# A change to a kernel

A Trainium2 kernel in raw Bass. Each change is traced through the code before it is run; then its result is given, and at the end why.

## The inputs

From the reference program:

~~~python
kernel_name = 'mk_dlrm_tower_d1_rec_r8_26dc84'
~~~

The reference program's inputs, by name, type and shape:

~~~text
dense_ctx: float32 [512, 16]
ids: int32 [512, 26]
tbl_0: float32 [125000, 32]
tbl_1: float32 [1250, 32]
tbl_2: float32 [12500, 32]
tbl_3: float32 [125000, 32]
tbl_4: float32 [125000, 32]
tbl_5: float32 [12500, 32]
tbl_6: float32 [12500, 32]
tbl_7: float32 [125000, 32]
tbl_8: float32 [12500, 32]
tbl_9: float32 [125000, 32]
tbl_10: float32 [12500, 32]
tbl_11: float32 [125000, 32]
tbl_12: float32 [125000, 32]
tbl_13: float32 [1250, 32]
tbl_14: float32 [1000, 32]
tbl_15: float32 [1250, 32]
tbl_16: float32 [12500, 32]
tbl_17: float32 [12500, 32]
tbl_18: float32 [1250, 32]
tbl_19: float32 [1250, 32]
tbl_20: float32 [1000, 32]
tbl_21: float32 [1000, 32]
tbl_22: float32 [1000, 32]
tbl_23: float32 [1250, 32]
tbl_24: float32 [1250, 32]
tbl_25: float32 [1250, 32]
W_top1: float32 [272, 512]
b_top1: float32 [512]
W_top2: float32 [512, 256]
b_top2: float32 [256]
W_top3: float32 [256, 1]
L0_rec_W1: float32 [128, 26, 26]
L0_rec_b1: float32 [128]
L0_rec_W2: float32 [128, 128, 26]
L0_rec_b2: float32 [128]
~~~

## The kernel

This version passes the check below.

~~~python
import concourse.bass as bass
from concourse import mybir
from contextlib import ExitStack
B, F, K, H = 512, 26, 32, 128
P = 128
TILES = B // P
Q = P // K
CH = P // Q
NA, NB = 14, 12
HA, HB = NA // 2, NB // 2
ONE = F
NF = F + 1
WA, WB = 3, 2
SA, SB = WA + 1, WB + 1
QA, QB = HA * SA, HB * SB + HB // 2
IA, IB = 2 * QA, 2 * QB
PA = IA + HA * HA
PBO = IB + 1 + HB * HB
GUEST = PBO + IB + 1
B_ONE = 96
RB = B_ONE + NB
CROSS = PA + PBO
PAIRS = CROSS + NB * NA
PK = 64
XA, XB = HA + WA, HB + WB
EB = 2 * XA
EW = EB + 2 * XB
COL_ONE, COL_B = NA, NA + 1
GT = 3
GX = NB - GT
V1_COLS = ((0, PA), (PA, PBO + GT * NA), (CROSS + GT * NA, GX * NA))
D_IN, M1, M2 = 16, 512, 256
EG = 4
NE = CH // EG
PARTS = ((0, 4), (4, 12), (16, 16))
LOOKED = (20, 21)
NL, CUTS = len(LOOKED), 3
VP, VS = 125, 8
REST = B - P
BY_ACT = 2
BD_B = 2 * Q - BY_ACT
L1_TAKEN_AT = 1
BANK = 512
def pair_columns():
    half_a = [(x, (x + s - WA) % HA) for s in range(SA) for x in range(HA)]
    half_b = [(x, (x + s) % HB) for s in range(SB) for x in range(HB)] + [(x, x + SB) for x in range(HB // 2)]
    shifted = lambda pairs, f: [(x + f, y + f) for x, y in pairs]
    across = lambda f, n: [(f + x, f + n + y) for x in range(n) for y in range(n)]
    a = half_a + shifted(half_a, HA) + across(0, HA)
    b = shifted(half_b, NA) + shifted(half_b, NA + HB) + [(ONE, ONE)] + across(NA, HB)
    return a + b + [(a, NA + b) for b in range(NB) for a in range(NA)]
def build(nc, ids, tables, ids_looked, row_of, w1_xy, w1_yx, w2, b2, dense, wt1, bt1, wt2, bt2, wt3, ident_in, out):
    fp32, i32, fp16, bf16 = mybir.dt.float32, mybir.dt.int32, mybir.dt.float16, mybir.dt.bfloat16
    ALU, ACT = mybir.AluOpType, mybir.ActivationFunctionType
    ctx = ExitStack()
    with ctx:
        def sb(name, shape, dt=fp32):
            return ctx.enter_context(nc.sbuf_tensor(name, shape, dt))
        def sem(name):
            return ctx.enter_context(nc.semaphore(name))
        idx = sb("idx", [P, TILES, F], i32)
        rows = sb("rows", [P, F, K])
        ex = sb("ex", [P, CH, EW])
        bd = sb("bd", [P, CH, Q, NF])
        prod = sb("prod", [P, CH, PA + RB])
        TA = sb("TA", [PA, 1 + NB, P])
        TB = sb("TB", [GUEST, NA + 1, P])
        PTA = sb("PTA", [PK + IA, HA, P])
        inner = sb("inner", [IB + 1, NB, P])
        b_one = sb("b_one", [NB, NA, P])
        gram = sb("gram", [GX * NA, P])
        w1a = sb("w1a", [H, PAIRS])
        w1b = sb("w1b", [H, PAIRS])
        w1s = sb("w1s", [H, PAIRS])
        w2s = sb("w2s", [H, F, H])
        Fw = sb("Fw", [H, F, CROSS])
        Fa = sb("Fa", [H, 2 * XA, NB, 2 * XA])
        Fb = sb("Fb", [H, 2 * XB, 2 * XB, NA])
        Fa1 = sb("Fa1", [H, XA, XA, HA])
        Fa2 = sb("Fa2", [H, XA, HA, XA])
        Fb1 = sb("Fb1", [H, XB, XB, HB])
        Fb2 = sb("Fb2", [H, XB, HB, XB])
        wPA = sb("wPA", [PK + IA, HA, H])
        w_inner = sb("w_inner", [IB + 1, NB, H])
        v1 = sb("v1", [P, 3, H])
        ident = sb("identity", [P, P])
        lids = sb("looked_ids", [VP, NL, REST], i32)
        lids16 = sb("looked_ids_fp16", [VP, NL, REST], fp16)
        row_no = sb("row_no", [VP, VS])
        tab = sb("tab", [VP, NL, VS, K])
        rest = sb("tab_rest", [VP, NL, VS, K])
        cuts = sb("tab_parts", [VP, NL, VS, CUTS, K], bf16)
        hot = sb("one_hot", [VP, NL, VS, REST], bf16)
        looked = sb("looked", [P, TILES, NL, K])
        b2s = sb("b2s", [H, 1])
        b2k = sb("b2k", [H, 1])
        den = sb("den", [D_IN, B])
        t1 = sb("t1", [P, 3, M1])
        t2 = sb("t2", [P, M1 // P, M2])
        t3 = sb("t3", [P, M2 // P])
        c1 = sb("c1", [P, M1 // P])
        c2 = sb("c2", [P, M2 // P])
        Y = sb("Y", [1, B])
        def in_place_of(tensor, start, shape):
            axes = "abcd"[:len(tensor.shape) - 1]
            flat = tensor[0:shape[0]].rearrange(f"p {' '.join(axes)} -> p ({' '.join(axes)})")
            return flat[:, start:start + shape[1] * shape[2]].rearrange("p (x y) -> p x y", y=shape[2])
        wA = in_place_of(Fa, 0, [PA, NB, H])
        wB = in_place_of(Fa, NB * H, [GUEST, NA, H])
        hd = in_place_of(w2s, 0, [P, M1 // P, B])
        h1 = in_place_of(Fb, 0, [P, M1 // P, P])
        h2 = in_place_of(Fb, M1, [P, M2 // P, P])
        Z = in_place_of(Fb, M1 + M2, [P, 2, P])
        scrap = sb("scrap", [1, 1])
        ps = [ctx.enter_context(nc.psum_tensor(f"ps{i}", [P, BANK], fp32)) for i in range(8)]
        psA, psB = ps[0:2], ps[2:4]
        psZ = ps[5], ps[4]
        psH1, psH2 = ps[6:8]
        psY = psH2[0:1, M2:M2 + P]
        psV = ps[3]
        psL = lambda t: (ps[7] if t < 3 else ps[5])[:, (t - 1) % 2 * NL * CUTS * K:((t - 1) % 2 + 1) * NL * CUTS * K]
        ids_in, pairs_in, ident_in_sb = sem("ids_in"), sem("pairs_in"), sem("identity_in")
        W2_CUTS = ((NA, NA + 4), (NA + 4, F), (0, NA // 2), (NA // 2, NA))
        w2_in = [sem(f"w2_part{n}_in") for n in range(len(W2_CUTS))]
        top_in = sem("top_in")
        lids_in, row_no_in, tab_in, lids_ready = sem("looked_ids_in"), sem("row_numbers_in"), sem("looked_tables_in"), sem("looked_ids_ready")
        part_cut, rest_left, hot_ready = sem("table_part_cut"), sem("table_rest_left"), sem("one_hot_ready")
        looked_done, looked_kept, looked_placed = sem("looked_up_in_psum"), sem("looked_up_in_sbuf"), sem("looked_up_placed")
        a_rows, b_rows = sem("a_rows_gathered"), [sem("b1_rows_gathered"), sem("b2_rows_gathered")]
        a_taken, b_taken = sem("a_rows_transposed"), [sem("b1_rows_transposed"), sem("b2_rows_transposed")]
        b2_in, b2_ready = sem("b2_in"), sem("b2_ready")
        cleared, ones_set, gap_set = sem("cleared"), sem("ones_set"), sem("gaps_set")
        w1_sum, w1_ready = sem("w1_summed"), sem("w1_ready")
        f_done = sem("f_in_psum")
        f_kept = [sem("f_in_sbuf_by_act"), sem("f_in_sbuf_by_dve")]
        tr_done = sem("transposed_in_psum")
        tr_kept = [sem("transposed_in_sbuf_by_act"), sem("transposed_in_sbuf_by_dve")]
        v_done, v_kept = sem("z1_weights_in_psum"), sem("z1_weights_in_sbuf")
        a_wrapped, b_wrapped = sem("a_fields_repeated"), sem("b_fields_repeated")
        bd_a, bd_b = sem("a_fields_in_block_diagonal"), sem("b_fields_in_block_diagonal_by_dve")
        bd_act = sem("b2_fields_in_block_diagonal_by_act")
        a_prods, b1_prods, b_prods = sem("a_products_ready"), sem("b1_products_ready"), sem("b_products_ready")
        hd_done, hd_kept, h1_sum = sem("dense_part_in_psum"), sem("dense_part_in_sbuf"), sem("h1_summed")
        a_mom_done, b_mom_done = sem("a_moments_in_psum"), sem("b_moments_in_psum")
        a_mom_kept, b_mom_kept = sem("a_moments_in_sbuf"), sem("b_moments_in_sbuf")
        a1_a2_copies, fa_wrapped, fold_copies, fold_step = sem("a1_a2_copies"), sem("fa_j_repeated"), sem("fold_copies"), sem("fold_step")
        inner_folded, mixed_folded = sem("inner_weights_folded"), sem("mixed_weights_folded")
        gram_in, guests_in, w_guests_in = sem("gram_in"), sem("guests_in"), sem("guest_weights_in")
        z_done, z_kept = sem("z_in_psum"), sem("z_in_sbuf")
        h1_done, h1_kept = sem("h1_in_psum"), sem("h1_in_sbuf")
        h1_kept_act = sem("last_h1_in_sbuf_by_act")
        h2_done, h2_kept = sem("h2_in_psum"), sem("h2_in_sbuf")
        y_done, y_kept = sem("y_in_psum"), sem("y_in_sbuf")
        out_done = sem("out_written")
        by_dve = [n % 2 == 1 and n < 14 for n in range(F)]
        taken = lambda n: sum(d == by_dve[n] for d in by_dve[:n + 1])
        f_order = list(range(NA, F)) + list(range(NA))
        def in_banks(slots):
            return [slots[i:i + 4] for i in range(0, len(slots), 4)]
        early = in_banks([("PB", j) for j in range(NA, F)]) + in_banks([("PA", j) for j in range(NA)])
        late = in_banks([("A", j) for j in range(NA, F)]) + in_banks([("B", j) for j in range(NA)])
        banks = early + late
        bank_of = [4 + n % 4 for n in range(len(early))] + [7, 6, 5, 0, 1, 2, 3]
        weights_by_dve = [n >= len(early) and (n - len(early)) % 2 == 1 for n in range(len(banks))]
        weights_taken = lambda n: sum(d == weights_by_dve[n] for d in weights_by_dve[:n + 1])
        block = ctx.enter_context(nc.Block())
        def view(tensor, start, steps):
            base = tensor[:]
            return bass.AP(base.tensor, base.offset + start, [list(base.ap[0])] + ([[s, n] for s, n in steps if n > 1] or [[1, 1]]))
        def diagonal_a(copy, q):
            part = slice(q * K, (q + 1) * K)
            src = ex[part, :, 0:2 * XA].rearrange("p c (u f) -> p c u f", u=2)[:, :, :, WA:]
            return copy(bd[part, :, q, 0:NA].rearrange("p c (u f) -> p c u f", u=2), src)
        def diagonal_b(copy, q, u):
            part, e0, col = slice(q * K, (q + 1) * K), EB + u * XB, COL_B + u * HB
            return copy(bd[part, :, q, col:col + HB], ex[part, :, e0:e0 + HB])
        def take_f(copy, n):
            j, bank = f_order[n], ps[n % 8]
            copy(Fw[:, j, :], bank[:, 0:CROSS])
            if j < NA:
                mixed = bank[:, CROSS:PAIRS].rearrange("h (b u a) -> h b u a", b=NB, u=2)
                to = Fa[:, j // HA * XA + WA + j % HA].rearrange("h b (u a) -> h b u a", u=2)
                copy(to[:, :, :, 0:WA], mixed[:, :, :, HA - WA:])
                return copy(to[:, :, :, WA:], mixed)
            j -= NA
            mixed = bank[:, CROSS:PAIRS].rearrange("h (u b a) -> h u b a", u=2, a=NA)
            to = Fb[:, j // HB * XB + j % HB].rearrange("h (u b) a -> h u b a", u=2)
            copy(to[:, :, HB:, :], mixed[:, :, 0:WB, :])
            return copy(to[:, :, 0:HB, :], mixed)
        def take_moments(copy, kind, k):
            def put(dst, rows, start, n, col, row=0):
                src = (psA if kind == "A" else psB)[k % 2][row:row + rows, 0:EG * Q * NF]
                return copy(dst[start:start + rows].rearrange("p j (q c) -> p c q j", q=Q)[:, k * EG:(k + 1) * EG],
                            src.rearrange("p (c q j) -> p c q j", c=EG, q=Q)[:, :, :, col:col + n])
            if kind == "A":
                put(TA, PA, 0, 1 + NB, COL_ONE)
                put(PTA, IA, 0, HA, 0)
                return put(PTA, IA, PK, HA, HA)
            put(inner, IB + 1, 0, NB, COL_B)
            put(TB, PBO, 0, NA + 1, 0)
            return put(b_one, NB, 0, NA, 0, B_ONE)
        def take_weights(copy, n):
            src = ps[bank_of[n]][:].rearrange("p (s h) -> p s h", h=H)
            runs = []
            for s, (kind, j) in enumerate(banks[n]):
                if kind == "A":
                    place = (wA, 0, PA, j - NA)
                elif kind == "B":
                    place = (wB, 0, PBO, j)
                elif kind == "PA":
                    place = (wPA, j // HA * PK, IA, j % HA)
                else:
                    place = (w_inner, 0, IB + 1, j - NA)
                if runs and runs[-1][1][:3] == place[:3]:
                    runs[-1][2] += 1
                else:
                    runs.append([s, place, 1])
            for s, (dst, start, rows, at), count in runs:
                i = copy(dst[start:start + rows, at:at + count, :], src[0:rows, s:s + count, :])
            return i
        by_half = lambda t: t[:].rearrange("h (u j) b a -> h u j (b a)", u=2)
        @block.sync
        def _(sp):
            sp.dma_start(idx[:], ids.rearrange("(t p) f -> p t f", p=P)).then_inc(ids_in, 16)
            for n, (lo, hi) in enumerate(W2_CUTS):
                sp.dma_start(w2s[:, lo:hi, :], w2[:, lo:hi, :]).then_inc(w2_in[n], 16)
                if n == 0:
                    sp.dma_start(lids[:], ids_looked[:, P:B].partition_broadcast(VP)).then_inc(lids_in, 16)
                    sp.dma_start(row_no[:], row_of).then_inc(row_no_in, 16)
            for l, f in enumerate(LOOKED):
                sp.dma_start(tab[:, l], tables[f].rearrange("(p v) k -> p v k", p=VP)).then_inc(tab_in, 16)
            sp.dma_start(t1[:, 0:2, :], wt1[0:2 * P, :].rearrange("(s p) n -> p s n", p=P)).then_inc(top_in, 16)
            sp.dma_start(t1[0:D_IN, 2, :], wt1[2 * P:2 * P + D_IN, :]).then_inc(top_in, 16)
            sp.dma_start(t2[:], wt2.rearrange("(s p) n -> p s n", p=P)).then_inc(top_in, 16)
            sp.dma_start(t3[:], wt3).then_inc(top_in, 16)
            sp.dma_start(c1[:], bt1).then_inc(top_in, 16)
            sp.dma_start(c2[:], bt2).then_inc(top_in, 16)
            sp.dma_start(den[:], dense).then_inc(top_in, 16)
            sp.wait_ge(tr_kept[0], len(early))
            sp.wait_ge(mixed_folded, 2)
            sp.dma_start(wB[PBO:GUEST, 0:NB, :], w_inner[:]).then_inc(w_guests_in, 16)
            with sp.Fori(NE, NE * TILES + 1, NE) as count:
                sp.wait_ge(b_mom_kept, count)
                sp.wait_ge(z_kept, count)
                sp.dma_start(TB[PBO:GUEST, 0:NB, :], inner[:]).then_inc(guests_in, 16)
                sp.dma_start(TB[PBO:PBO + GT * NA, NA, :], b_one[0:GT]).then_inc(gram_in, 16)
                sp.dma_start(gram[:], b_one[GT:NB]).then_inc(gram_in, 16)
            sp.wait_ge(y_kept, TILES)
            sp.dma_start(out, Y[:]).then_inc(out_done, 16)
            sp.wait_ge(out_done, 16)
        @block.gpsimd
        def _(pool):
            nc.gpsimd.memset(PTA[32:PK], 0.0).then_inc(gap_set, 1)
            pool.wait_ge(ids_in, 16)
            for t in range(TILES):
                for f in range(F):
                    if t > 0 and f in LOOKED:
                        continue
                    if t > 0 and f == 0:
                        pool.wait_ge(a_taken, t)
                    if t > 0 and f in (NA, max(LOOKED) + 1):
                        pool.wait_ge(b_taken[(f - NA) // HB], t)
                    nc.gpsimd.indirect_dma_start(
                        rows[:, f, :], None, tables[f],
                        bass.IndirectOffsetOnAxis(ap=idx[:, t, f:f + 1], axis=0),
                    ).then_inc(a_rows if f < NA else b_rows[(f - NA) // HB], 16)
        @block.vector
        def _(dve):
            nc.vector.memset(bd[:], 0.0).then_inc(cleared, 1)
            dve.wait_ge(pairs_in, 32)
            nc.vector.tensor_tensor(w1s[:], w1a[:], w1b[:], ALU.add).then_inc(w1_sum, 1)
            dve.wait_ge(w1_sum, 1)
            for c, step, n in ((WA * HA, QA, HA), (PA, QB, HB), (PA + IB, 1, 1)):
                for_both = [(step, 2), (1, n)] if n > 1 else [(1, 1)]
                nc.vector.tensor_copy(view(w1s, c, for_both), view(w1a, c, for_both)).then_inc(w1_ready, 1)
            nc.vector.memset(prod[:, :, PA + IB:PA + IB + 1], 1.0).then_inc(ones_set, 1)
            dve.wait_ge(cleared, 1)
            for q in range(Q):
                nc.vector.memset(bd[q * K:(q + 1) * K, :, q, COL_ONE:COL_ONE + 1], 1.0).then_inc(ones_set, 1)
            nc.vector.memset(wPA[32:PK], 0.0).then_inc(ones_set, 1)
            nc.vector.memset(prod[:, :, PA + PBO:PA + B_ONE], 0.0).then_inc(ones_set, 1)
            def one_hot(steps):
                for n in steps:
                    if n == 0:
                        dve.wait_ge(row_no_in, 16)
                        dve.wait_ge(lids_ready, 1)
                    l, v = divmod(n, VS)
                    nc.vector.tensor_scalar(hot[:, l, v, :], lids16[:, l, :], row_no[:, v:v + 1], None,
                                            ALU.is_equal).then_inc(hot_ready, 1)
            def table_rest(n):
                dve.wait_ge(part_cut, n + 1)
                if n > 0:
                    dve.wait_ge(rest_left, n)
                nc.vector.tensor_tensor(rest[:], (rest if n else tab)[:], cuts[:, :, :, n, :],
                                        ALU.subtract).then_inc(rest_left, 1)
            hot_steps = {3: range(0, 6), 5: range(6, 10), 7: range(10, 13), 11: range(13, 16)}
            for n in range(F):
                if by_dve[n]:
                    one_hot(hot_steps.get(n, ()))
                    if n in (9, 13):
                        table_rest(n // 4 - 2)
                    dve.wait_ge(f_done, n + 1)
                    take_f(nc.vector.tensor_copy, n).then_inc(f_kept[1], 1)
            dve.wait_ge(b2_in, 16)
            nc.vector.tensor_scalar(b2k[:], b2s[:], float(K), None, ALU.mult).then_inc(b2_ready, 1)
            def circle(c0, chunks, col, e0, wrap, shifts, n):
                return nc.vector.tensor_tensor(
                    view(prod, c0 * (PA + RB) + col, [(PA + RB, chunks), (n, shifts), (1, n)]),
                    view(ex, c0 * EW + e0, [(EW, chunks), (0, shifts), (1, n)]),
                    view(ex, c0 * EW + e0 - wrap, [(EW, chunks), (1, shifts), (1, n)]), ALU.mult)
            def across(c0, chunks, col, e0, e1, n):
                return nc.vector.tensor_tensor(
                    view(prod, c0 * (PA + RB) + col, [(PA + RB, chunks), (n, n), (1, n)]),
                    view(ex, c0 * EW + e0, [(EW, chunks), (1, n), (0, n)]),
                    view(ex, c0 * EW + e1, [(EW, chunks), (0, n), (1, n)]), ALU.mult)
            def halves(lo, hi, width):
                first = 0 if width == XA else EB
                return ex[:, :, first:first + 2 * width].rearrange("p c (u f) -> p c u f", u=2)[:, :, :, lo:hi]
            def arrive_a(t):
                dve.wait_ge(a_rows, 16 * NA * t + 16 * NA)
                for u in range(2):
                    i = nc.vector.transpose(ex[:, :, u * XA + WA:(u + 1) * XA].rearrange("p c f -> p f c"),
                                            rows[:, u * HA:(u + 1) * HA, :])
                i.then_inc(a_taken, 1)
            def part_a(t, used):
                dve.wait_ge(a_taken, t + 1)
                nc.vector.tensor_copy(halves(0, WA, XA), halves(HA, XA, XA)).then_inc(a_wrapped, 1)
                if used is not None:
                    dve.wait_ge(b_mom_done, used)
                for q in range(Q):
                    diagonal_a(nc.vector.tensor_copy, q).then_inc(bd_a, 1)
                across(0, CH, IA, WA, XA + WA, HA)
                dve.wait_ge(a_wrapped, t + 1)
                for u in range(2):
                    i = circle(0, CH, u * QA, u * XA + WA, WA, SA, HA)
                i.then_inc(a_prods, 1)
            def arrive_b(u, t):
                e0 = EB + u * XB
                if u == 0:
                    dve.wait_ge(b_rows[0], 16 * HB * t + 16 * HB)
                else:
                    dve.wait_ge(b_rows[1], 16 * (HB - NL) * t + 16 * HB)
                nc.vector.transpose(ex[:, :, e0:e0 + HB].rearrange("p c f -> p f c"),
                                    rows[:, NA + u * HB:NA + (u + 1) * HB, :]).then_inc(b_taken[u], 1)
                dve.wait_ge(b_taken[u], t + 1)
                nc.vector.tensor_copy(ex[:, :, e0 + HB:e0 + XB], ex[:, :, e0:e0 + WB]).then_inc(b_wrapped, 1)
            def inside_b(u, c0, chunks):
                e0, col, c = EB + u * XB, PA + u * QB, slice(c0, c0 + chunks)
                one = PA + B_ONE + u * HB
                nc.vector.tensor_copy(prod[:, c, one:one + HB], ex[:, c, e0:e0 + HB])
                nc.vector.tensor_tensor(prod[:, c, col + SB * HB:col + QB], ex[:, c, e0:e0 + SB],
                                        ex[:, c, e0 + SB:e0 + HB], ALU.mult)
                return circle(c0, chunks, col, e0, 0, SB, HB)
            def place_looked(t):
                if isinstance(t, int) and t == 0:
                    return
                nc.vector.tensor_copy(rows[:, LOOKED[0]:LOOKED[0] + NL, :].rearrange("p f k -> p (f k)"),
                                      looked[:, bass.ds(t, 1), :, :].rearrange("p t f k -> p (t f k)")
                                      ).then_inc(looked_placed, 1)
                dve.wait_ge(looked_placed, t)
            def part_b(t):
                arrive_b(0, t)
                for q in range(Q):
                    diagonal_b(nc.vector.tensor_copy, q, 0).then_inc(bd_b, 1)
                dve.wait_ge(b_wrapped, 2 * t + 1)
                inside_b(0, 0, CH).then_inc(b1_prods, 1)
                place_looked(t)
                arrive_b(1, t)
                for q in range(BY_ACT, Q):
                    diagonal_b(nc.vector.tensor_copy, q, 1).then_inc(bd_b, 1)
                dve.wait_ge(b_wrapped, 2 * t + 2)
                for c0, chunks in PARTS:
                    across(c0, chunks, PA + IB + 1, EB, EB + XB, HB)
                    inside_b(1, c0, chunks).then_inc(b_prods, 1)
                dve.wait_ge(bd_a, Q * t + Q)
                dve.wait_ge(bd_b, BD_B * t + BD_B)
                dve.wait_ge(bd_act, BY_ACT * t + BY_ACT)
                dve.wait_ge(a_prods, t + 1)
                dve.wait_ge(b1_prods, t + 1)
                dve.wait_ge(b_prods, len(PARTS) * t + len(PARTS))
            def first_layer(t):
                dve.wait_ge(h1_done, t + 1)
                nc.vector.tensor_tensor(h1[:], psH1[:].rearrange("p (m n) -> p m n", n=P),
                                        hd[:, :, bass.ds(t * P, P)], ALU.add).then_inc(h1_sum, 1)
                dve.wait_ge(h1_sum, t + 1)
                nc.vector.tensor_scalar(h1[:], h1[:], 0.0, None, ALU.max).then_inc(h1_kept, 1)
            def add(to, steps, source, start, source_steps):
                dst = view(Fw, to, steps)
                return nc.vector.tensor_tensor(dst, dst, view(source, start, source_steps), ALU.add)
            def fold_a(base, n_j, source, start, sj, sx, sy, second):
                full = SA - second
                at, shift = (WA * sx, sy) if not second else (WA * sy, sx)
                return add(base, [(CROSS, n_j), (HA, full), (1, HA)],
                           source, start + at, [(sj, n_j), (shift, full), (sx + sy, HA)])
            def fold_b(base, n_j, source, start, sj, sx, sy, second):
                shift = sy if second else sx
                add(base + second * HB, [(CROSS, n_j), (HB, SB - second), (1, HB)],
                    source, start + second * shift, [(sj, n_j), (shift, SB - second), (sx + sy, HB)])
                return add(base + SB * HB, [(CROSS, n_j), (1, HB // 2)],
                           source, start + SB * shift, [(sj, n_j), (sx + sy, HB // 2)])
            AJ, BJ = NB * 2 * XA, 2 * XB * NA
            def fold_inside_b(second):
                fold_b((NA + HB) * CROSS + PA, HB, Fb1, 0, 1, XB * HB, HB, second)
                return fold_b(NA * CROSS + PA + QB, HB, Fb2, 0, XB, HB * XB, 1, second)
            def fold_inside_a(second):
                fold_a(HA * CROSS, HA, Fa1, 0, 1, XA * HA, HA, second)
                return fold_a(QA, HA, Fa2, 0, XA, HA * XA, 1, second)
            def fold_mixed_a(second, half_pairs):
                if half_pairs:
                    for u in range(2):
                        i = fold_a(NA * CROSS + u * QA, NB, Fa, u * XA * (AJ + 1), 2 * XA, AJ, 1, second)
                    return i
                first, other = ((1, HA), (AJ, HA)) if second else ((AJ, HA), (1, HA))
                return add(NA * CROSS + IA, [(CROSS, NB), (HA, HA), (1, HA)], Fa,
                           (XA + WA) * AJ + WA if second else WA * AJ + XA + WA, [(2 * XA, NB), first, other])
            def fold_mixed_b(second, half_pairs):
                if half_pairs:
                    for u in range(2):
                        i = fold_b(PA + u * QB, NA, Fb, u * XB * (BJ + NA), 1, BJ, NA, second)
                    return i
                first, other = ((NA, HB), (BJ, HB)) if second else ((BJ, HB), (NA, HB))
                return add(PA + IB + 1, [(CROSS, NA), (HB, HB), (1, HB)], Fb,
                           XB * BJ if second else XB * NA, [(1, NA), first, other])
            dve.wait_ge(f_kept[0], sum(not d for d in by_dve[:NB]))
            dve.wait_ge(f_kept[1], sum(by_dve[:NB]))
            nc.vector.tensor_copy(by_half(Fb)[:, :, HB:XB], by_half(Fb)[:, :, 0:WB])
            b_across = Fw[:, NA:F, PA + IB + 1:CROSS]
            for u, to in enumerate((Fb1, Fb2)):
                src = b_across[:, u * HB:(u + 1) * HB].rearrange("h j (x y) -> h j x y", y=HB)
                nc.vector.tensor_copy(to[:, 0:HB, 0:HB, 0:HB], src)
                if u == 0:
                    nc.vector.tensor_copy(to[:, 0:HB, HB:XB, :], src[:, :, 0:WB, :])
                else:
                    nc.vector.tensor_copy(to[:, 0:HB, :, HB:XB], src[:, :, :, 0:WB])
                i = nc.vector.tensor_copy(to[:, HB:XB, 0:HB, 0:HB], src[:, 0:WB])
            i.then_inc(fold_copies, 1)
            dve.wait_ge(fold_copies, 1)
            fold_inside_b(0).then_inc(fold_step, 1)
            dve.wait_ge(fold_step, 1)
            fold_inside_b(1).then_inc(inner_folded, 1)
            arrive_a(0)
            part_a(0, None)
            dve.wait_ge(a1_a2_copies, 1)
            fold_inside_a(0).then_inc(fold_step, 1)
            dve.wait_ge(fold_step, 2)
            fold_inside_a(1).then_inc(inner_folded, 1)
            part_b(0)
            def take_b_moments(k, count):
                dve.wait_ge(b_mom_done, count)
                take_moments(nc.vector.tensor_copy, "B", k).then_inc(b_mom_kept, 1)
            dve.wait_ge(f_kept[0], F - sum(by_dve))
            dve.wait_ge(f_kept[1], sum(by_dve))
            fold_mixed_a(0, True)
            fold_mixed_a(0, False).then_inc(fold_step, 1)
            for k in range(NE):
                take_b_moments(k, k + 1)
                if k == NE - 2:
                    for t in range(1, TILES):
                        dve.wait_ge(looked_done, t)
                        nc.vector.tensor_reduce(looked[:, t, :, :],
                                                psL(t).rearrange("p (l s k) -> p l k s", l=NL, s=CUTS),
                                                mybir.AxisListType.X, ALU.add).then_inc(looked_kept, 1)
                    dve.wait_ge(looked_kept, TILES - 1)
                if k == 0:
                    fold_mixed_b(0, True)
                if k == 1:
                    fold_mixed_b(0, False).then_inc(fold_step, 1)
                if k == 2:
                    dve.wait_ge(fa_wrapped, 1)
                    dve.wait_ge(fold_step, 3)
                    fold_mixed_a(1, True)
                if k == 3:
                    fold_mixed_a(1, False).then_inc(mixed_folded, 1)
                if k == 4:
                    dve.wait_ge(fold_step, 4)
                    fold_mixed_b(1, True)
                if k == 5:
                    fold_mixed_b(1, False).then_inc(mixed_folded, 1)
            arrive_a(1)
            for n in range(len(banks)):
                if weights_by_dve[n]:
                    dve.wait_ge(tr_done, n + 1)
                    take_weights(nc.vector.tensor_copy, n).then_inc(tr_kept[1], 1)
            part_a(1, NE)
            part_b(1)
            for k in range(NE):
                take_b_moments(k, NE + k + 1)
                if k == L1_TAKEN_AT:
                    first_layer(0)
            with dve.Fori(2, TILES) as t:
                arrive_a(t)
                part_a(t, NE * t)
                part_b(t)
                for k in range(NE):
                    take_b_moments(k, NE * t + (k + 1))
                    if k == L1_TAKEN_AT:
                        first_layer(t - 1)
            for m in range(M1 // P):
                dve.wait_ge(h1_done, TILES + m)
                nc.vector.tensor_tensor(h1[:, m, :], ps[m][:, 0:P], hd[:, m, B - P:B], ALU.add).then_inc(h1_sum, 1)
        @block.scalar
        def _(act):
            act.dma_start(w1a[:], w1_xy).then_inc(pairs_in, 16)
            act.dma_start(w1b[:], w1_yx).then_inc(pairs_in, 16)
            act.dma_start(ident[:], ident_in).then_inc(ident_in_sb, 16)
            act.dma_start(b2s[:], b2).then_inc(b2_in, 16)
            def table_part(n):
                if n == 0:
                    act.wait_ge(tab_in, 16 * NL)
                else:
                    act.wait_ge(rest_left, n)
                nc.scalar.copy(cuts[:, :, :, n, :], (rest if n else tab)[:]).then_inc(part_cut, 1)
            for n in range(F):
                if not by_dve[n]:
                    act.wait_ge(f_done, n + 1)
                    take_f(nc.scalar.copy, n).then_inc(f_kept[0], 1)
                if n == 0:
                    act.wait_ge(lids_in, 16)
                    nc.scalar.copy(lids16[:], lids[:]).then_inc(lids_ready, 1)
                if n in (6, 10, 14):
                    table_part(n // 4 - 1)
            act.wait_ge(f_kept[1], sum(by_dve))
            act.wait_ge(f_kept[0], F - sum(by_dve))
            for u, to in enumerate((Fa1, Fa2)):
                src = Fw[:, u * HA:(u + 1) * HA, IA:PA].rearrange("h j (x y) -> h j x y", y=HA)
                main = to[:, :, WA:, :] if u == 0 else to[:, :, :, WA:]
                nc.scalar.copy(main[:, WA:], src)
                if u == 0:
                    nc.scalar.copy(to[:, WA:, 0:WA, :], src[:, :, HA - WA:, :])
                else:
                    nc.scalar.copy(to[:, WA:, :, 0:WA], src[:, :, :, HA - WA:])
                i = nc.scalar.copy(main[:, 0:WA], src[:, HA - WA:])
            i.then_inc(a1_a2_copies, 1)
            act.wait_ge(v_done, 1)
            for s, (_, n) in enumerate(V1_COLS):
                i = nc.scalar.copy(v1[0:n, s, :], psV[0:n, s * H:(s + 1) * H])
            i.then_inc(v_kept, 1)
            act.wait_ge(top_in, 7 * 16)
            for m in range(M1 // P):
                act.wait_ge(hd_done, m + 1)
                nc.scalar.activation(hd[:, m, :], ps[4 + m][:], ACT.Identity, bias=c1[:, m:m + 1]).then_inc(hd_kept, 1)
            def take_a_moments(k, count):
                act.wait_ge(a_mom_done, count)
                take_moments(nc.scalar.copy, "A", k).then_inc(a_mom_kept, 1)
            def take_z(s, count):
                act.wait_ge(z_done, count)
                nc.scalar.activation(Z[:, s, :], psZ[s][:, 0:P], ACT.Identity,
                                     bias=b2k[:] if s else 0.0).then_inc(z_kept, NE // 2)
            def take_h2(t):
                act.wait_ge(h2_done, t + 1)
                for m in range(M2 // P):
                    i = nc.scalar.activation(h2[:, m, :], psH2[:, m * P:(m + 1) * P], ACT.Relu, bias=c2[:, m:m + 1])
                i.then_inc(h2_kept, 1)
            def take_y(t):
                act.wait_ge(y_done, t + 1)
                nc.scalar.copy(Y[:, bass.ds(t * P, P)], psY).then_inc(y_kept, 1)
            def take_weights_of(group):
                for n in group:
                    if not weights_by_dve[n]:
                        act.wait_ge(tr_done, n + 1)
                        take_weights(nc.scalar.copy, n).then_inc(tr_kept[0], 1)
            act.wait_ge(ones_set, 1 + Q + 2)
            take_weights_of(range(len(early)))
            nc.scalar.copy(by_half(Fa)[:, :, 0:WA], by_half(Fa)[:, :, HA:XA]).then_inc(fa_wrapped, 1)
            act.wait_ge(gap_set, 1)
            act.wait_ge(cleared, 1)
            act.wait_ge(v_kept, 1)
            nc.scalar.copy(scrap[:], v1[0:1, 0, 0:1]).then_inc(z_kept, NE)
            def diagonal_b2(t):
                act.wait_ge(b_taken[1], t + 1)
                for q in range(BY_ACT):
                    diagonal_b(nc.scalar.copy, q, 1).then_inc(bd_act, 1)
            diagonal_b2(0)
            for k in range(NE):
                take_a_moments(k, k + 1)
            take_weights_of(range(len(early), len(banks)))
            act.wait_ge(b2_ready, 1)
            take_z(1, 1)
            diagonal_b2(1)
            take_z(0, 2)
            with act.Fori(0, TILES - 2) as t:
                for k in range(NE):
                    take_a_moments(k, NE * t + (NE + k + 1))
                take_h2(t)
                take_z(1, 2 * t + 3)
                take_y(t)
                diagonal_b2(t + 2)
                take_z(0, 2 * t + 4)
            for k in range(NE):
                take_a_moments(k, NE * (TILES - 1) + k + 1)
            take_h2(TILES - 2)
            take_z(1, 2 * TILES - 1)
            take_y(TILES - 2)
            take_z(0, 2 * TILES)
            for m in range(M1 // P):
                act.wait_ge(h1_sum, TILES + m)
                nc.scalar.activation(h1[:, m, :], h1[:, m, :], ACT.Relu).then_inc(h1_kept_act, 1)
            for m in range(M2 // P):
                act.wait_ge(h2_done, TILES + m)
                nc.scalar.activation(h2[:, m, :], ps[6 + m][:, 0:P], ACT.Relu, bias=c2[:, m:m + 1]).then_inc(h2_kept, 1)
            act.wait_ge(y_done, TILES)
            nc.scalar.copy(Y[:, B - P:B], psZ[1][0:1, 0:P]).then_inc(y_kept, 1)
        @block.tensor
        def _(pe):
            pe.wait_ge(w1_ready, 3)
            for n, j in enumerate(f_order):
                for m, (lo, hi) in enumerate(W2_CUTS):
                    if j == lo:
                        pe.wait_ge(w2_in[m], 16)
                if n >= 8:
                    pe.wait_ge(f_kept[by_dve[n - 8]], taken(n - 8))
                nc.tensor.matmul(ps[n % 8][:, 0:PAIRS], w2s[:, j, :], w1s[:],
                                 start=True, stop=True).then_inc(f_done, 1)
            pe.wait_ge(ident_in_sb, 16)
            n = F - 8 + 1
            pe.wait_ge(f_kept[by_dve[n]], taken(n))
            for s, (c, n) in enumerate(V1_COLS):
                i = nc.tensor.transpose(psV[0:n, s * H:(s + 1) * H], w1s[:, c:c + n], ident[:])
            i.then_inc(v_done, 1)
            pe.wait_ge(top_in, 7 * 16)
            for m in range(M1 // P):
                pe.wait_ge(f_kept[by_dve[F - 6 + m]], taken(F - 6 + m))
                nc.tensor.matmul(ps[4 + m][:], t1[0:D_IN, 2, m * P:(m + 1) * P], den[:],
                                 start=True, stop=True).then_inc(hd_done, 1)
            def moments(k, tile, reuse):
                if k == 0:
                    pe.wait_ge(bd_a, Q * tile + Q)
                    pe.wait_ge(bd_b, BD_B * tile + BD_B)
                    pe.wait_ge(bd_act, BY_ACT * tile + BY_ACT)
                    pe.wait_ge(a_prods, tile + 1)
                    pe.wait_ge(b1_prods, tile + 1)
                for n, (c0, _) in enumerate(PARTS):
                    if k * EG == c0:
                        pe.wait_ge(b_prods, len(PARTS) * tile + (n + 1))
                for bank, col, n, done, kept in ((psA[k % 2], 0, PA, a_mom_done, a_mom_kept),
                                                 (psB[k % 2], PA, RB, b_mom_done, b_mom_kept)):
                    if reuse is not None:
                        pe.wait_ge(kept, reuse)
                    for e in range(EG):
                        c = k * EG + e
                        i = nc.tensor.matmul(bank[0:n, e * Q * NF:(e + 1) * Q * NF], prod[:, c, col:col + n],
                                             bd[:, c, :, :], start=True, stop=True)
                    i.then_inc(done, 1)
            def weights_kept(kinds):
                n = max(n for n, slots in enumerate(banks) if slots[0][0] in kinds)
                for by in (False, True):
                    pe.wait_ge(tr_kept[by], sum(d == by for d in weights_by_dve[:n + 1]))
            def z2_layer(t, first=False):
                if first:
                    weights_kept(("A",))
                pe.wait_ge(a_mom_kept, NE * t + NE)
                pe.wait_ge(b_mom_kept, NE * t + NE)
                pe.wait_ge(z_kept, NE * t + NE)
                terms = ([(wA[:, j, :], TA[:, 1 + j, :]) for j in range(NB)] +
                         [(wPA[:, j, :], PTA[:, j, :]) for j in range(HA)] +
                         [(wB[0:PBO, j, :], TB[0:PBO, j, :]) for j in range(NB, NA)] +
                         [(wB[:, j, :], TB[:, j, :]) for j in range(NB)])
                for n, (w, x) in enumerate(terms):
                    if first and n == NB + HA:
                        weights_kept(("B",))
                    if n == len(terms) - NB:
                        if first:
                            pe.wait_ge(w_guests_in, 16)
                        pe.wait_ge(guests_in, 16 * t + 16)
                    i = nc.tensor.matmul(psZ[1][:, 0:P], w, x, start=(n == 0), stop=(n == len(terms) - 1))
                i.then_inc(z_done, 1)
            def z1_layer(t):
                nc.tensor.matmul(psZ[0][:, 0:P], v1[0:PA, 0, :], TA[:, 0, :], start=True, stop=False)
                pe.wait_ge(gram_in, 32 * t + 32)
                n = V1_COLS[1][1]
                nc.tensor.matmul(psZ[0][:, 0:P], v1[0:n, 1, :], TB[0:n, NA, :], start=False, stop=False)
                i = nc.tensor.matmul(psZ[0][:, 0:P], v1[0:GX * NA, 2, :], gram[:], start=False, stop=True)
                i.then_inc(z_done, 1)
            def layer1(t):
                for s, kept in ((1, NE + NE // 2), (0, 2 * NE)):
                    pe.wait_ge(z_kept, NE * t + kept)
                    for m in range(M1 // P):
                        i = nc.tensor.matmul(psH1[:, m * P:(m + 1) * P], t1[:, s, m * P:(m + 1) * P], Z[:, s, :],
                                             start=(s == 1 and m == 0), stop=(s == 0 and m == M1 // P - 1))
                i.then_inc(h1_done, 1)
            def layer2(t):
                pe.wait_ge(h1_kept, t + 1)
                for m in range(M2 // P):
                    for s in range(M1 // P):
                        i = nc.tensor.matmul(psH2[:, m * P:(m + 1) * P], t2[:, s, m * P:(m + 1) * P], h1[:, s, :],
                                             start=(s == 0), stop=(s == M1 // P - 1))
                i.then_inc(h2_done, 1)
            def layer3(t):
                pe.wait_ge(h2_kept, t + 1)
                for s in range(M2 // P):
                    i = nc.tensor.matmul(psY, t3[:, s:s + 1], h2[:, s, :], start=(s == 0), stop=(s == M2 // P - 1))
                i.then_inc(y_done, 1)
            def transpose_weights(group):
                for n in group:
                    if n < 4:
                        pe.wait_ge(hd_kept, n + 1)
                    elif n < len(early):
                        pe.wait_ge(tr_kept[0], weights_taken(n - 4))
                    for s, (kind, j) in enumerate(banks[n]):
                        c, m = {"A": (0, PA), "B": (PA, PBO), "PA": (0, IA), "PB": (PA, IB + 1)}[kind]
                        i = nc.tensor.transpose(ps[bank_of[n]][0:m, s * H:(s + 1) * H], Fw[:, j, c:c + m], ident[:])
                    i.then_inc(tr_done, 1)
            in_b = len(in_banks(range(NB)))
            pe.wait_ge(inner_folded, 1)
            transpose_weights(range(in_b))
            pe.wait_ge(inner_folded, 2)
            transpose_weights(range(in_b, len(early)))
            pe.wait_ge(hot_ready, NL * VS)
            pe.wait_ge(part_cut, CUTS)
            pe.wait_ge(tr_kept[0], weights_taken(5))
            for t in range(1, TILES):
                for l in range(NL):
                    o = psL(t)[:, l * CUTS * K:(l + 1) * CUTS * K]
                    for v in range(VS):
                        i = nc.tensor.matmul(o, hot[:, l, v, (t - 1) * P:t * P],
                                             cuts[:, l, v].rearrange("p s k -> p (s k)"), start=(v == 0), stop=(v == VS - 1))
                i.then_inc(looked_done, 1)
            pe.wait_ge(v_kept, 1)
            pe.wait_ge(ones_set, 1 + Q + 2)
            for k in range(NE):
                moments(k, 0, k - 1 if k >= 2 else None)
            pe.wait_ge(looked_kept, TILES - 1)
            pe.wait_ge(tr_kept[0], len(early))
            pe.wait_ge(mixed_folded, 1)
            transpose_weights([n for n, slots in enumerate(banks) if slots[0][0] == "A"])
            pe.wait_ge(a_mom_kept, NE)
            pe.wait_ge(b_mom_kept, NE)
            pe.wait_ge(mixed_folded, 2)
            transpose_weights([n for n, slots in enumerate(banks) if slots[0][0] == "B"])
            z2_layer(0, first=True)
            z1_layer(0)
            with pe.Fori(0, TILES - 1) as t:
                layer1(t)
                for k in range(NE):
                    moments(k, t + 1, NE * t + (NE + max(0, k - 1)))
                layer2(t)
                z2_layer(t + 1)
                layer3(t)
                z1_layer(t + 1)
            last = NE * (TILES - 1)
            for s, kept in ((1, last + NE + NE // 2), (0, last + 2 * NE)):
                pe.wait_ge(z_kept, kept)
                for m in range(M1 // P):
                    i = nc.tensor.matmul(ps[m][:, 0:P], t1[:, s, m * P:(m + 1) * P], Z[:, s, :],
                                         start=(s == 1), stop=(s == 0))
                    if s == 0:
                        i.then_inc(h1_done, 1)
            for s in range(M1 // P):
                pe.wait_ge(h1_kept_act, s + 1)
                for m in range(M2 // P):
                    i = nc.tensor.matmul(ps[6 + m][:, 0:P], t2[:, s, m * P:(m + 1) * P], h1[:, s, :],
                                         start=(s == 0), stop=(s == M1 // P - 1))
                    if s == M1 // P - 1:
                        i.then_inc(h2_done, 1)
            for s in range(M2 // P):
                pe.wait_ge(h2_kept, TILES + s)
                i = nc.tensor.matmul(psZ[1][0:1, 0:P], t3[:, s:s + 1], h2[:, s, :], start=(s == 0), stop=(s == M2 // P - 1))
            i.then_inc(y_done, 1)
def kernel(**inputs):
    import numpy as np
    import concourse.bacc as bacc
    from concourse.bass_utils import run_bass_kernel_spmd
    a = {k: np.asarray(v) for k, v in inputs.items()}
    w1, b1 = a["L0_rec_W1"], a["L0_rec_b1"]
    padded = np.zeros((H, NF, NF), w1.dtype)
    padded[:, :F, :F] = w1
    padded[:, F, F] = b1
    x, y = np.array(pair_columns()).T
    arrays = {
        "ids": np.ascontiguousarray(a["ids"]),
        "w1_xy": np.ascontiguousarray(padded[:, x, y]),
        "w1_yx": np.ascontiguousarray(padded[:, y, x]),
        "w2": np.ascontiguousarray(a["L0_rec_W2"].transpose(1, 2, 0)),
        "b2": np.ascontiguousarray(a["L0_rec_b2"].reshape(H, 1)),
        "dense": np.ascontiguousarray(a["dense_ctx"].T),
        "wt1": np.ascontiguousarray(a["W_top1"]),
        "bt1": np.ascontiguousarray(a["b_top1"].reshape(M1 // P, P).T),
        "wt2": np.ascontiguousarray(a["W_top2"]),
        "bt2": np.ascontiguousarray(a["b_top2"].reshape(M2 // P, P).T),
        "wt3": np.ascontiguousarray(a["W_top3"].reshape(M2 // P, P).T),
        "ident": np.eye(P, dtype=np.float32),
    }
    arrays["ids_looked"] = np.ascontiguousarray(a["ids"][:, LOOKED[0]:LOOKED[0] + NL].T)
    arrays["row_of"] = np.arange(VP * VS, dtype=np.float32).reshape(VP, VS)
    for f in range(F):
        arrays[f"tbl_{f}"] = np.ascontiguousarray(a[f"tbl_{f}"])
    nc = bacc.Bacc("TRN2", target_bir_lowering=False, num_devices=1)
    ap = {n: nc.dram_tensor(n, v.shape, mybir.dt.from_np(v.dtype), kind="ExternalInput").ap() for n, v in arrays.items()}
    out = nc.dram_tensor("y", (1, B), mybir.dt.float32, kind="ExternalOutput").ap()
    build(nc, ap["ids"], [ap[f"tbl_{f}"] for f in range(F)], ap["ids_looked"], ap["row_of"], ap["w1_xy"], ap["w1_yx"], ap["w2"], ap["b2"],
          ap["dense"], ap["wt1"], ap["bt1"], ap["wt2"], ap["bt2"], ap["wt3"], ap["ident"], out)
    r = run_bass_kernel_spmd(nc, [arrays], core_ids=[0])
    return r.results[0]["y"].reshape(B, 1)
~~~

## The check

Each version is built for the chip and then run in the instruction-level simulator with its race detector on. The run must end, and the outputs must be finite and agree with the reference within bounds. A version can fail by a data race, a semaphore race, a deadlock, NaN or inf, wrong values, a read of memory that it has not written, or a refusal by the build. The simulator fills memory that was never written with NaN and refuses most reads of bytes that still belong to an earlier tile. The race detector takes semaphore waits and drains, with what follows from them, as order. Queue order serves between TensorE's matmuls and transposes, except in the row-tile case below; on another engine it does not order a compute instruction's write after an earlier compute instruction's read, whatever the distance. It also counts as data races, when nothing orders them, two engines on one PSUM bank and 32-partition quadrant, reads included; two matmuls from different row tiles of one tiling mode into one bank and quadrant; and two Pool instructions in which different Q7 cores both read or both write the same 16 partitions, the cores being counted from each operand's start partition. A wait on an engine's compute instruction covers its earlier compute instructions. Most reads of SBUF or PSUM bytes last written under another tensor's name are refused, padding included.

## Change 1, to the kernel above

~~~diff
--- before.py
+++ after.py
@@ -40,6 +40,7 @@
 BY_ACT = 2
 BD_B = 2 * Q - BY_ACT
 L1_TAKEN_AT = 1
+WARM_UP = 3
 BANK = 512
 def pair_columns():
     half_a = [(x, (x + s - WA) % HA) for s in range(SA) for x in range(HA)]
@@ -129,6 +130,7 @@
         a_rows, b_rows = sem("a_rows_gathered"), [sem("b1_rows_gathered"), sem("b2_rows_gathered")]
         a_taken, b_taken = sem("a_rows_transposed"), [sem("b1_rows_transposed"), sem("b2_rows_transposed")]
         b2_in, b2_ready = sem("b2_in"), sem("b2_ready")
+        zeros_set = sem("zeros_set")
         cleared, ones_set, gap_set = sem("cleared"), sem("ones_set"), sem("gaps_set")
         w1_sum, w1_ready = sem("w1_summed"), sem("w1_ready")
         f_done = sem("f_in_psum")
@@ -160,7 +162,7 @@
         early = in_banks([("PB", j) for j in range(NA, F)]) + in_banks([("PA", j) for j in range(NA)])
         late = in_banks([("A", j) for j in range(NA, F)]) + in_banks([("B", j) for j in range(NA)])
         banks = early + late
-        bank_of = [4 + n % 4 for n in range(len(early))] + [7, 6, 5, 0, 1, 2, 3]
+        bank_of = [4 + n % 4 for n in range(len(early))] + [4, 6, 0, 7, 5, 1, 2]
         weights_by_dve = [n >= len(early) and (n - len(early)) % 2 == 1 for n in range(len(banks))]
         weights_taken = lambda n: sum(d == weights_by_dve[n] for d in weights_by_dve[:n + 1])
         block = ctx.enter_context(nc.Block())
@@ -266,6 +268,7 @@
                     ).then_inc(a_rows if f < NA else b_rows[(f - NA) // HB], 16)
         @block.vector
         def _(dve):
+            nc.vector.memset(Fa1[:], 0.0).then_inc(zeros_set, 1)
             nc.vector.memset(bd[:], 0.0).then_inc(cleared, 1)
             dve.wait_ge(pairs_in, 32)
             nc.vector.tensor_tensor(w1s[:], w1a[:], w1b[:], ALU.add).then_inc(w1_sum, 1)
@@ -602,6 +605,10 @@
             nc.scalar.copy(Y[:, B - P:B], psZ[1][0:1, 0:P]).then_inc(y_kept, 1)
         @block.tensor
         def _(pe):
+            pe.wait_ge(zeros_set, 1)
+            zeros = Fa1[:].rearrange("h j x y -> h (j x y)")
+            for _ in range(WARM_UP):
+                nc.tensor.matmul(ps[7][:, 0:3 * P], zeros[:, 0:P], zeros[:, 0:3 * P], start=True, stop=True)
             pe.wait_ge(w1_ready, 3)
             for n, j in enumerate(f_order):
                 for m, (lo, hi) in enumerate(W2_CUTS):
@@ -719,11 +726,11 @@
             pe.wait_ge(ones_set, 1 + Q + 2)
             for k in range(NE):
                 moments(k, 0, k - 1 if k >= 2 else None)
-            pe.wait_ge(looked_kept, TILES - 1)
             pe.wait_ge(tr_kept[0], len(early))
+            pe.wait_ge(a_mom_kept, NE)
             pe.wait_ge(mixed_folded, 1)
             transpose_weights([n for n, slots in enumerate(banks) if slots[0][0] == "A"])
-            pe.wait_ge(a_mom_kept, NE)
+            pe.wait_ge(looked_kept, TILES - 1)
             pe.wait_ge(b_mom_kept, NE)
             pe.wait_ge(mixed_folded, 2)
             transpose_weights([n for n, slots in enumerate(banks) if slots[0][0] == "B"])
~~~

### Trace

1. The hunks, in order.
 - `WARM_UP = 3`: a constant.
 - `zeros_set`: one new semaphore.
 - `bank_of`: the seven late banks go from 7,6,5,0,1,2,3 to 4,6,0,7,5,1,2.
 - VectorE: `memset(Fa1[:], 0.0)` comes first and increments `zeros_set`.
 - TensorE: a wait on `zeros_set`, then three matmuls reading `Fa1` and writing `ps[7][:, 0:384]`.
 - TensorE later: `a_mom_kept` moves ahead of the "A" transposes and `looked_kept` moves behind them.

2. Warm-up operands. `Fa1` is [128, 10, 10, 7], so 700 fp32 per partition. The slices 0:128 and 0:384 fit. The output is 384 fp32 = 1536 bytes, inside one 2 KiB bank, which meets the PSUM rule in the Trainium skill's "PSUM — Partial Sum Buffer". All 128 rows of the array are used. The memset writes every byte under the name `Fa1`, and `zeros_set` reaches 1 exactly once.

3. Does anything overwrite `Fa1` while TensorE reads it? The next writer is ScalarE, in the `Fa1, Fa2` copies. It first waits `f_done` values, and each comes from a matmul issued after the warm-ups; a wait on an instruction covers its earlier ones. The memset against the same copies follows zeros_set -> TensorE -> f_done -> ScalarE. VectorE's fold reads `Fa1` after `a1_a2_copies`. Both edges exist.

4. Does `ps[7]` keep warm-up residue? The n = 7 matmul has `start=True` over 0:PAIRS, and queue order serves between these TensorE matmuls, which both use all 128 rows. Its reader waits `f_done` 8. No reader precedes it.

5. Bank indices. PB gives 3 groups and PA gives 4, so `early` = 7 on banks 4,5,6,7,4,5,6. Late A is n = 7,8,9 on banks 4,6,0; late B is n = 10..13 on 7,5,1,2. VectorE takes n = 8,10,12; ScalarE takes 7,9,11,13. The length is still 14.

6. Late A writes. Bank 4 was last read for n = 4 and bank 6 for n = 6, both by ScalarE; `pe.wait_ge(tr_kept[0], len(early))` asks for 7. Bank 0 is `psA[0]`, last read by ScalarE for k = 6; `pe.wait_ge(a_mom_kept, NE)` asks for 8, now before these transposes. Can VectorE still be reading the looked-up results? Those are in `ps[7]` (t = 1,2) and `ps[5]` (t = 3), and b moments are in banks 2 and 3. None of 4, 6, 0 is among them, so the removed early wait guards nothing here.

7. Late B writes. Banks 7 and 5: the reduces are covered by `looked_kept` 3, and early n = 3 and n = 5 by `tr_kept[0]` 7. Bank 1 is `psA[1]`, covered by `a_mom_kept` 8. Bank 2 is `psB[0]`, covered by `b_mom_kept` 8. All four waits stand ahead of n = 10.

8. Does `z2_layer(0)` write `ps[4]` while n = 7 is still there? `weights_kept(("A",))` has n = 9, so it asks `tr_kept[0]` for 7 + 2 = 9 and `tr_kept[1]` for 1. The bank-4 copy is ScalarE's eighth, so it is finished. `z1_layer(0)` writes `ps[5]` after `weights_kept(("B",))`, which asks for 11 and 3; n = 11 on bank 5 is inside that.

9. Tile 1 and later. `layer1(0)` writes `ps[6]` and the moments write banks 0..3, all after the 11 and 3. The first moments wait for kept 8; at k = 7 of tile 1 the value is 8 + 6 = 14. `ps[7]` as `psH2` follows too. Mid-loop counts do not change.

10. Could the moved waits form a cycle? ScalarE takes all eight a moments before `take_weights_of(late)`, needing only `a_mom_done`, which TensorE has already issued. VectorE posts `mixed_folded` 1 at k = 3, 2 at k = 5 and `looked_kept` at k = 6, needing `looked_done` and `fa_wrapped`, not a late `tr_done`. Its first late wait follows `arrive_a(1)`. No loop appears.

11. Overlaid SBUF. `wA` and `wB` lie in `Fa`. The copies into them wait `tr_done` of late transposes, which follow `mixed_folded` 1, and that follows the last `Fa` fold; the sync DMA into `wB` waits `mixed_folded` 2. Moving `looked_kept` does not touch this chain; `looked` itself is written and read by VectorE, with its own `looked_kept` wait.

12. Copies read 105 rows for A and 79 for B, exactly what the transposes write. No SBUF is added, and only one more semaphore.

13. The riskiest new access is the "A" transpose into `ps[0]`, closed by `pe.wait_ge(a_mom_kept, NE)` directly ahead; next is `ps[4]` reused by z2, closed by `weights_kept(("A",))`. No fault was found, so the forecast is a pass.

Verdict before the run: it passes the check (chance of passing: 95 in 100).

### Result

The version passed the check.

## Why change 1 passed

A near version failed with a data race:

~~~text
RaceCondition: Single-core race (core 0)
WRITE(bd) without proper synchronization with prior op READ(bd) which is PE instruction #3, but this WRITE is only synchronized with PE instructions through #0.
Prior Instruction I-1188 :  PE Matmult out=[dt.float32@ps7_set:[[512, 128], [1, 432]]] in=[dt.float32@bd_set:[[3456, 128], [1, 432]], dt.float32@bd_set:[[3456, 128], [1, 128]]] start_tensor_calc=True stop_tensor_calc=True tile_size=(128, 128) tile_position=(0, 0) 
Current Instruction I-405 : DVE Memset wait:S[cleared]>=2 out=[dt.float32@bd_set+14:[[3456, 32], [108, 32]]] mode=Const constant=1065353216  update:S[ones_set]++1
~~~

From that version to this one:

~~~diff
--- before.py
+++ after.py
@@ -131,4 +131,5 @@
         a_taken, b_taken = sem("a_rows_transposed"), [sem("b1_rows_transposed"), sem("b2_rows_transposed")]
         b2_in, b2_ready = sem("b2_in"), sem("b2_ready")
+        zeros_set = sem("zeros_set")
         cleared, ones_set, gap_set = sem("cleared"), sem("ones_set"), sem("gaps_set")
         w1_sum, w1_ready = sem("w1_summed"), sem("w1_ready")
@@ -268,6 +269,6 @@
         @block.vector
         def _(dve):
-            nc.vector.memset(bd[:, 0:EG], 0.0).then_inc(cleared, 1)
-            nc.vector.memset(bd[:, EG:CH], 0.0).then_inc(cleared, 1)
+            nc.vector.memset(Fa1[:], 0.0).then_inc(zeros_set, 1)
+            nc.vector.memset(bd[:], 0.0).then_inc(cleared, 1)
             dve.wait_ge(pairs_in, 32)
             nc.vector.tensor_tensor(w1s[:], w1a[:], w1b[:], ALU.add).then_inc(w1_sum, 1)
@@ -277,5 +278,5 @@
                 nc.vector.tensor_copy(view(w1s, c, for_both), view(w1a, c, for_both)).then_inc(w1_ready, 1)
             nc.vector.memset(prod[:, :, PA + IB:PA + IB + 1], 1.0).then_inc(ones_set, 1)
-            dve.wait_ge(cleared, 2)
+            dve.wait_ge(cleared, 1)
             for q in range(Q):
                 nc.vector.memset(bd[q * K:(q + 1) * K, :, q, COL_ONE:COL_ONE + 1], 1.0).then_inc(ones_set, 1)
@@ -566,5 +567,5 @@
             nc.scalar.copy(by_half(Fa)[:, :, 0:WA], by_half(Fa)[:, :, HA:XA]).then_inc(fa_wrapped, 1)
             act.wait_ge(gap_set, 1)
-            act.wait_ge(cleared, 2)
+            act.wait_ge(cleared, 1)
             act.wait_ge(v_kept, 1)
             nc.scalar.copy(scrap[:], v1[0:1, 0, 0:1]).then_inc(z_kept, NE)
@@ -605,8 +606,8 @@
         @block.tensor
         def _(pe):
-            pe.wait_ge(cleared, 1)
-            zeros = bd[:, 0:EG].rearrange("p c q f -> p (c q f)")
+            pe.wait_ge(zeros_set, 1)
+            zeros = Fa1[:].rearrange("h j x y -> h (j x y)")
             for _ in range(WARM_UP):
-                nc.tensor.matmul(ps[7][:, 0:EG * Q * NF], zeros[:, 0:P], zeros, start=True, stop=True)
+                nc.tensor.matmul(ps[7][:, 0:3 * P], zeros[:, 0:P], zeros[:, 0:3 * P], start=True, stop=True)
             pe.wait_ge(w1_ready, 3)
             for n, j in enumerate(f_order):
~~~

The warm-up matmuls add TensorE reads of a buffer that another engine later overwrites, so the weak place is the next write to that buffer.

Here the buffer is `Fa1`. Its next writes are ScalarE's `for u, to in enumerate((Fa1, Fa2))` copies. ScalarE reaches them only after `act.wait_ge(f_done, n + 1)`, the first for n = 0. Every `f_done` increment sits on a matmul issued after the three warm-ups, and by the check's rule a wait on an engine's compute instruction covers its earlier compute instructions.

The near version read `bd[:, 0:EG]` instead: 4·4·27 = 432 columns, as in the message. Its third warm-up, PE #3, reads `bd`. DVE I-405 then writes `bd` at +14, which is `COL_ONE`, for q = 0. That memset waits only on `cleared`, which is VectorE's own semaphore. The message says it is synchronized with PE only through #0.

In this version the same `memset(bd[q * K:(q + 1) * K, :, q, COL_ONE:COL_ONE + 1], 1.0)` stands, but no early matmul reads `bd`. The first such read is in `moments`, after `ones_set` reaches 1 + 4 + 2 = 7. The deciding rule, that a write after another engine's read needs a wait reaching that read, comes from the check and the message.

On a chip. No chip run of this version is shown, and a pass in the simulator leaves that open.

The trace in hindsight. Step 3 decided it: it asked who next overwrites `Fa1` and found the edge through `f_done`, which is exactly what the near version lacked for `bd`. 

The recount agrees: 10·10·7 = 700 elements, 7 early and 7 late banks, ScalarE's 9 and 11, VectorE's 1 and 3, 8 + 6 = 14, and 105 and 79 rows. Step 13 ranks the `ps[0]` and `ps[4]` reuse as riskiest; the near run shows the warm-up operand was a place where a close variant did fail. The pass settles, for the simulator, the doubts over the new bank order and the moved waits in steps 6 to 10.

To carry over. When dummy matmuls are put at the head of a TensorE queue, find the next writer of the SBUF buffer they read, and check that a wait, its own or one passed on through another engine, puts it behind an increment on the last of them or on a TensorE compute instruction or drain issued after them.
